# Graph network with attention, MLP and relational message-passing layers

A Trainium2 kernel in raw Bass, and a series of changes to it. Each change is traced through the code, then its result is given.

Each layer runs as a table phase, an edge pass and a finish phase; `phase` gives each its own semaphores and ends it with an all-engine barrier. Table phases multiply batches of node features by weights on the Tensor engine, and the sync engine stores the resulting rows to DRAM. The edge pass takes groups of 1024 edges: sync loads indices and operands into rings of four slots, GpSimd gathers table rows, Vector builds one-hot matrices and edge values, Scalar applies activations, and Tensor sums the messages into PSUM by one-hot matmuls. Vector then adds each sum into a window of `net.acc`. Counting semaphores order the engines against each other, with `depth` setting how far an engine may run ahead on the pipelined fast path and on the serial slow path.

## The inputs

The reference program's inputs, by name, type and shape:

~~~text
x: float32 [6250, 128]
src: int32 [106250]
dst: int32 [106250]
edge_attr_32: float32 [106250, 32]
edge_type_8: int32 [106250]
L0_gnn_coeffs_t: float32 [3]
L0_gnn_lin_weight: float32 [3, 128, 128]
L0_gnn_lin_bias: float32 [3, 128]
L0_gnn_att_src: float32 [3, 1, 4, 32]
L0_gnn_att_dst: float32 [3, 1, 4, 32]
L1_gnn_W1: float32 [160, 256]
L1_gnn_b1: float32 [256]
L1_gnn_g1: float32 [256]
L1_gnn_be1: float32 [256]
L1_gnn_W2: float32 [256, 128]
L1_gnn_b2: float32 [128]
L1_gnn_Wu: float32 [256, 128]
L1_gnn_bu: float32 [128]
L1_gnn_gu: float32 [128]
L1_gnn_beu: float32 [128]
L2_gnn_W: float32 [8, 128, 128]
L2_gnn_bias_term: float32 [8, 128]
L2_gnn_gate_weight: float32 [8, 128, 1]
L2_gnn_gate_bias: float32 [8, 1]
L2_gnn_loop_weight: float32 [128, 128]
L3_gnn_W: float32 [128, 128]
L3_gnn_att_src: float32 [1, 4, 32]
L3_gnn_att_dst: float32 [1, 4, 32]
L3_gnn_bias: float32 [128]
L3_gnn_gamma: float32 [128]
L3_gnn_beta: float32 [128]
~~~

## The kernel

This version passes the check below. Parts that the changes do not touch are left out, as marked.

~~~python
import concourse.bass as bass
from concourse import mybir
import numpy as np
from collections import namedtuple
from contextlib import ExitStack, contextmanager
F32 = mybir.dt.float32
I32 = mybir.dt.int32
ALU = mybir.AluOpType
ACT = mybir.ActivationFunctionType
AX = mybir.AxisListType
MAX_OVER_PARTITIONS = bass.bass_isa.ReduceOp.max
P = 128
F = 128
H = 4
C = F // H
HID = 2 * F
ED = 32
R = 8
T = 8
GE = T * P
RING = 4
TAB = 136
ONE, AS = F, F + 1
SUMS = AS + H
EPS = 1e-5
SOFTMAX_EPS = 1e-16
SLOPE = 0.2
SPREAD = 40.0
RSQRT_SEED = 0x5F3759DF
# ... lines 30 to 38 left out
def wait(eng, sem, value):
    if isinstance(value, int) and value <= 0:
        return
    eng.wait_ge(sem, value)
# ... lines 43 to 65 left out
class Net:
    def __init__(self, nc, ctx, sh, ins, out):
        self.nc, self.ctx, self.sh, self.ins, self.out = nc, ctx, sh, ins, out
        self.phases = 0
        def sb(name, shape, dt=F32):
            return ctx.enter_context(nc.sbuf_tensor(name, shape, dt))
# ... lines 72 to 87 left out
        def dram(name, shape, dt=F32):
            return nc.dram_tensor(name, shape, dt, kind="Internal").ap()
# ... lines 90 to 95 left out
def phase(net, names, rings=()):
    nc = net.nc
    net.phases += 1
    tag = f"_{net.phases}"
    sems = {n: nc.alloc_semaphore(n + tag) for n in names}
    for n in rings:
        sems[n] = [nc.alloc_semaphore(f"{n}{i}{tag}") for i in range(RING)]
    handles = []
    for s in sems.values():
        handles += s if isinstance(s, list) else [s]
    with ExitStack() as ctx:
        def sb(name, shape, dt=F32):
            return ctx.enter_context(nc.sbuf_tensor(name + tag, shape, dt))
        def ps(name, shape):
            return ctx.enter_context(nc.psum_tensor(name + tag, shape, F32))
        scope = namedtuple("Scope", ["sb", "ps", "block"] + list(sems))
        with nc.Block() as block:
            yield scope(sb, ps, block, **sems)
    nc.clear_and_free_semaphores(handles)
    nc.all_engine_barrier()
def spread(ap, shape):
    return ap.broadcast_to(shape)
def tiled(ap, n, width):
    return ap.unsqueeze(2).broadcast_to([P, n, width])
def over_tiles(ap, n, width):
    return ap.unsqueeze(1).broadcast_to([P, n, width])
# ... lines 122 to 151 left out
def prepare(net):
# ... lines 153 to 156 left out
    with phase(net, names) as s:
# ... lines 158 to 182 left out
        LOADS = 20
# ... lines 184 to 273 left out
        def _(pool):
            pool.wait_ge(s.flag_max, 1)
            nc.gpsimd.partition_all_reduce(worst_all[:, :], worst[:, 0:1], P, MAX_OVER_PARTITIONS).then_inc(s.flag_row, 1)
        @s.block.tensor
        def _(pe):
            pe.wait_ge(s.combined, 1)
            nc.tensor.transpose(pt[:, 0, :], wo[:, 0, :], net.ident[:, :])
            nc.tensor.transpose(pt[:, 1, :], wi[:, :], net.ident[:, :]).then_inc(s.turned, 1)
            pe.wait_ge(s.turned_copied, 1)
            nc.tensor.matmul(pf[:, 0:2 * H], wo[:, 0, :], fold[:, 0, :], start=True, stop=True)
            nc.tensor.matmul(pf[:, 16:16 + 2 * H], wo[:, 1, :], fold[:, 1, :], start=True, stop=True)
            nc.tensor.matmul(pf[0:1, 64:64 + 2 * H], bcol[:, :], fold[:, 0, :], start=True, stop=True).then_inc(s.folded, 1)
            pe.wait_ge(s.checked, 1)
            nc.tensor.matmul(pb[:, 0:sh.NG], net.ones_row[:, :], base_row[:, :], start=True, stop=True).then_inc(s.check_copied, 1)
def gat_tables(net, layer, keep_self):
    nc, sh = net.nc, net.sh
    names = ["x_staged", "x_turned", "xt_ready", "product", "evacuated", "stored",
             "bound", "bound_all", "adc_done", "adc_stored", "zero_done", "sp_passed"]
    with phase(net, names) as s:
        xb = s.sb("xb", [P, sh.NB, F])
        xt = s.sb("xt", [P, sh.NB, P])
        tab = s.sb("tab", [P, sh.NB, TAB])
        most = s.sb("most", [P, H])
        part = s.sb("part", [P, H])
# ... lines 298 to 305 left out
        def _(act):
            with act.Fori(0, sh.NBATCH) as i:
                wait(act, s.x_turned, i)
                nc.scalar.copy(xb[:, :, :], net.x[:, bass.ds(i * sh.NB, sh.NB), :]).then_inc(s.x_staged, 1)
                act.wait_ge(s.x_turned, i + 1)
                wait(act, s.product, i)
                nc.scalar.copy(xt[:, :, :], px[:, 0:sh.NB, :]).then_inc(s.xt_ready, 1)
        @s.block.tensor
        def _(pe):
            with pe.Fori(0, sh.NBATCH) as i:
                pe.wait_ge(s.x_staged, i + 1)
                wait(pe, s.xt_ready, i)
                for t in range(sh.NB):
                    last = nc.tensor.transpose(px[:, t, :], xb[:, t, :], net.ident[:, :])
                last.then_inc(s.x_turned, 1)
                pe.wait_ge(s.xt_ready, i + 1)
                wait(pe, s.evacuated, i)
                for t in range(sh.NB):
                    nc.tensor.matmul(ph[:, t, 0:TAB + 1], xt[:, t, :], w[:, :], start=True, stop=False)
                    last = nc.tensor.matmul(ph[:, t, 0:TAB + 1], net.ones_row[:, :], row[:, :], start=False, stop=True)
                last.then_inc(s.product, 1)
        @s.block.vector
        def _(dve):
# ... lines 329 to 331 left out
            with dve.Fori(0, sh.NBATCH) as i:
                dve.wait_ge(s.product, i + 1)
                wait(dve, s.stored, i * 16)
                nc.vector.tensor_copy(tab[:, :, 0:SUMS], ph[:, 0:sh.NB, 0:SUMS])
                nc.vector.tensor_copy(net.adc[:, bass.ds(i * sh.NB, sh.NB), 0:H], ph[:, 0:sh.NB, SUMS:SUMS + H])
# ... lines 337 to 341 left out
                nc.vector.tensor_tensor(most[:, :], most[:, :], part[:, :], ALU.max)
                dve.drain().then_inc(s.evacuated, 1)
            dve.drain().then_inc(s.bound, 1)
            nc.vector.memset(zeros[:, :], 0.0)
            dve.drain().then_inc(s.zero_done, 1)
            dve.wait_ge(s.bound_all, 1)
            nc.vector.tensor_tensor(work[:, :, :], net.adc[:, :, 0:H], over_tiles(most_all[:, :], sh.NT, H), ALU.add)
            dve.drain()
            nc.vector.scalar_tensor_tensor(net.adc[:, :, H:2 * H], work[:, :, :], SLOPE, work[:, :, :], ALU.mult, ALU.max)
            dve.drain().then_inc(s.adc_done, 1)
        @s.block.gpsimd
        def _(pool):
            nc.gpsimd.memset(net.acc[:, 0, :], 0.0)
            nc.gpsimd.memset(net.den[:, :], 0.0)
            pool.wait_ge(s.bound, 1)
            nc.gpsimd.partition_all_reduce(most_all[:, :], most[:, :], P, MAX_OVER_PARTITIONS).then_inc(s.bound_all, 1)
        @s.block.sync
        def _(sp):
            with sp.Fori(0, sh.NBATCH) as i:
                sp.wait_ge(s.evacuated, i + 1)
                sp.sem_inc(s.sp_passed, 1)
                sp.dma_start(table[:, bass.ds(i * sh.NB, sh.NB), :], tab[:, :, :]).then_inc(s.stored, 16)
            sp.wait_ge(s.zero_done, 1)
            sp.dma_start(net.adc_table[sh.NP:sh.NW, :], zeros[:, :]).then_inc(s.adc_stored, 16)
            sp.wait_ge(s.adc_done, 1)
            sp.dma_start(net.adc_table[0:sh.NP, :].rearrange("(t p) c -> p t c", p=P), net.adc[:, :, :]).then_inc(s.adc_stored, 16)
            sp.wait_ge(s.stored, sh.NBATCH * 16)
            sp.wait_ge(s.adc_stored, 32)
def pick(eng, net, program):
    if net.only is not None:
        program(net.only)
        return
    fits = eng.value_load(net.fits[0:1, 0:1], min_val=0, max_val=1)
    with eng.If(fits == 1):
        program(True)
    with eng.Else():
        program(False)
def window(eng, net, st, fast):
    if not fast:
        return st.base
    return eng.value_load(net.base_i[0:1, bass.ds(st.group, 1)], min_val=0, max_val=net.sh.NP - 1)
def base_column(net, st, fast):
    table = net.fast_base if fast else net.slow_base
    return table[:, bass.ds(st.col, 1)]
def edge_pass(net, kind):
# ... lines 387 to 392 left out
    rings = ["index_in", "operands_in", "gathered"]
    with phase(net, names, rings) as s:
        idx = s.sb("idx", [P, RING, T], I32)
        dsts = s.sb("dsts", [P, RING, T], I32)
        rows = s.sb("rows", [P, RING, T, width])
        reld = s.sb("reld", [P, 2, T])
        hot = s.sb("hot", [P, RING, T, P])
        if gat:
            drow = s.sb("drow", [P, RING, GE], I32)
            adw = s.sb("adw", [P, RING, 2 * H])
            hot_t = s.sb("hot_t", [P, 2, GE])
            iota_base = s.sb("iota_base", [P, 2])
            z = s.sb("z", [P, 2, T * H])
# ... lines 406 to 410 left out
        if mlp:
            eat = s.sb("eat", [ED, RING, GE])
            w1e = s.sb("w1e", [ED, HID])
            w1em = s.sb("w1em", [ED, 1])
            gamma = s.sb("gamma", [P, HID])
            beta = s.sb("beta", [P, HID])
            junk = s.sb("junk", [P, T, HID])
            stats = s.sb("stats", [P, 2, 4, T])
            p_pre = [s.ps(f"p_pre{k}", [P, T // 2, HID]) for k in range(2)]
            p_sum = [s.ps(f"p_sum{k}", [P, 2, P]) for k in range(2)]
        if rel:
            p_sum = [s.ps(f"p_sum{k}", [P, 512]) for k in range(2)]
        table = net.gat_table if gat else net.mlp_table if mlp else net.rel_table
        indices = net.rel_index if rel else a["src_cols"]
        def depth(fast, k):
            return k if fast else 1
        @s.block.sync
        def _(sp):
            def load(st, fast):
                ring = depth(fast, RING)
                wait(sp, s.onehot, st.n - ring + 1)
                if gat:
                    wait(sp, s.turned_onehot, st.n - ring + 1)
                    wait(sp, s.adc_gathered, st.n - ring + 1)
                if mlp:
                    wait(sp, s.summed, st.n - ring + 1)
                wait(sp, s.gathered[st.slot], st.visit * 16 * T)
                sp.sem_inc(s.sp_passed, 1)
                sp.dma_start(idx[:, st.slot, :], indices[bass.ds(st.group, 1), :, :].rearrange("g p t -> p (g t)")).then_inc(s.index_in[st.slot], 16)
                sp.dma_start(dsts[:, st.slot, :], a["dst_cols"][bass.ds(st.group, 1), :, :].rearrange("g p t -> p (g t)")).then_inc(s.operands_in[st.slot], 16)
                if gat:
                    first = window(sp, net, st, fast)
# ... lines 443 to 446 left out
            if mlp:
                sp.dma_start(w1e[:, :], a["L1_gnn_W1"][F:F + ED, :]).then_inc(s.weights_in, 16)
                sp.dma_start(gamma[:, :], a["L1_gnn_g1"].partition_broadcast(P)).then_inc(s.weights_in, 16)
                sp.dma_start(beta[:, :], a["L1_gnn_be1"].partition_broadcast(P)).then_inc(s.weights_in, 16)
            pick(sp, net, lambda fast: drive(sp, sh, [(lambda st: load(st, fast), 0)], fast))
        operands = 48 if gat else 32 if mlp else 16
        @s.block.gpsimd
        def _(pool):
            def gather(st, fast):
                pool.wait_ge(s.index_in[st.slot], (st.visit + 1) * 16)
                wait(pool, s.summed, st.n - depth(fast, RING) + 1)
                pool.sem_inc(s.pool_passed, 1)
                for t in range(T):
                    pool.indirect_dma_start(
                        out=rows[:, st.slot, t, :], out_offset=None, in_=table[:, :],
                        in_offset=bass.IndirectOffsetOnAxis(ap=idx[:, st.slot, t:t + 1], axis=0),
                    ).then_inc(s.gathered[st.slot], 16)
            pick(pool, net, lambda fast: drive(pool, sh, [(lambda st: gather(st, fast), 0)], fast))
        @s.block.vector
        def _(dve):
            def one_hot(st, fast):
                k = st.slot % 2
                dve.wait_ge(s.operands_in[st.slot], (st.visit + 1) * operands)
                wait(dve, s.summed, st.n - depth(fast, RING) + 1)
                nc.vector.tensor_scalar(reld[:, k, :], dsts[:, st.slot, :], base_column(net, st, fast), None, ALU.subtract)
                dve.drain()
                nc.vector.tensor_tensor(hot[:, st.slot, :, :], tiled(reld[:, k, :], T, P), over_tiles(net.iota_row[:, :], T, P), ALU.is_equal).then_inc(s.onehot, 1)
                if gat:
                    wait(dve, s.adc_gathered, st.n - depth(fast, 2) + 1)
                    nc.vector.tensor_tensor(iota_base[:, k:k + 1], net.iota_col[:, :], base_column(net, st, fast), ALU.add)
                    dve.drain()
                    nc.vector.tensor_scalar(hot_t[:, k, :], drow[:, st.slot, :], iota_base[:, k:k + 1], None, ALU.is_equal).then_inc(s.turned_onehot, 1)
            def logits(st, fast):
                k = st.slot % 2
                dve.wait_ge(s.adc_gathered, st.n + 1)
                dve.wait_ge(s.gathered[st.slot], (st.visit + 1) * 16 * T)
                wait(dve, s.weights_ready, st.n - depth(fast, 2) + 1)
                zk = z[:, k, :].rearrange("p (t h) -> p t h", h=H)
                z2k = z2[:, k, :].rearrange("p (t h) -> p t h", h=H)
# ... lines 486 to 490 left out
                dve.drain()
                nc.vector.tensor_scalar(z[:, k, :], z[:, k, :], 0.0, None, ALU.min).then_inc(s.logits, 1)
            def weigh(st, fast):
                dve.wait_ge(s.weights_ready, st.n + 1)
                hr = rows[:, st.slot, :, 0:F].rearrange("p t (h c) -> p t h c", c=C)
                wt = rows[:, st.slot, :, AS:AS + H].unsqueeze(3).broadcast_to([P, T, H, C])
                nc.vector.tensor_tensor(hr, hr, wt, ALU.mult).then_inc(s.messages, 1)
            def pre(st, fast):
                k = st.slot % 2
                dve.wait_ge(s.gathered[st.slot], (st.visit + 1) * 16 * T)
                for half in range(2):
                    dve.wait_ge(s.edge_product, 2 * st.n + half + 1)
                    tt = slice(half * T // 2, (half + 1) * T // 2)
                    nc.vector.tensor_tensor(rows[:, st.slot, tt, :], rows[:, st.slot, tt, :], p_pre[half][:, :, :], ALU.add).then_inc(s.pre, 1)
            def scale(st, fast):
                k = st.slot % 2
                dve.wait_ge(s.squared, st.n + 1)
                var, y, work, half = (stats[:, k, j, :] for j in range(4))
                nc.vector.tensor_scalar(var, var, 1.0 / HID, EPS, ALU.mult, ALU.add)
                dve.drain()
                rsqrt(nc, y, work, var, half)
                for t in range(T):
                    nc.vector.scalar_tensor_tensor(rows[:, st.slot, t, :], rows[:, st.slot, t, :], stats[:, k, 1, t:t + 1], gamma[:, :], ALU.mult, ALU.mult)
                dve.drain()
                nc.vector.tensor_tensor(rows[:, st.slot, :, :], rows[:, st.slot, :, :], over_tiles(beta[:, :], T, HID), ALU.add).then_inc(s.scaled, 1)
            def add(st, fast):
                k = st.slot % 2
                first = window(dve, net, st, fast)
                if gat:
                    dve.wait_ge(s.sums_turned, st.n + 1)
                    part, dpart = net.acc[:, 0, bass.ds(first, P)], net.den[:, bass.ds(first, P)]
                    nc.vector.tensor_tensor(part, part, p_turn[k][:, 0:P], ALU.add)
                    nc.vector.tensor_tensor(dpart, dpart, p_turn[k][0:1 + H, P:2 * P], ALU.add)
                elif mlp:
                    dve.wait_ge(s.summed, st.n + 1)
                    part = net.acc[:, :, bass.ds(first, P)]
                    nc.vector.tensor_tensor(part, part, p_sum[k][:, :, :], ALU.add)
                else:
                    dve.wait_ge(s.summed, st.n + 1)
                    part = net.acc[:, 0, bass.ds(first, P)]
                    nc.vector.tensor_tensor(part, part, p_sum[k][:, 0:P], ALU.add)
# ... lines 532 to 540 left out
            dve.drain().then_inc(s.always, 1)
            def program(fast):
                def of(stage):
                    return lambda st: stage(st, fast)
                if gat:
                    stages = [(of(logits), 1), (of(one_hot), 0), (of(weigh), 1), (of(add), 2)]
                    if not fast:
                        stages = [(of(one_hot), 0), (of(logits), 0), (of(weigh), 0), (of(add), 0)]
                elif mlp:
                    stages = [(of(one_hot), 0), (of(pre), 0), (of(scale), 1), (of(add), 2)]
                    if not fast:
                        stages = [(of(one_hot), 0), (of(pre), 0), (of(scale), 0), (of(add), 0)]
                else:
                    stages = [(of(one_hot), 0), (of(add), 1)]
                drive(dve, sh, stages, fast)
            pick(dve, net, program)
        @s.block.scalar
        def _(act):
            def weights(st, fast):
                k = st.slot % 2
                act.wait_ge(s.logits, st.n + 1)
                nc.scalar.activation(rows[:, st.slot, :, AS:AS + H], z[:, k, :].rearrange("p (t h) -> p t h", h=H), ACT.Exp).then_inc(s.weights_ready, 1)
            def copy_sums(st, fast):
                k = st.slot % 2
                act.wait_ge(s.summed, st.n + 1)
                wait(act, s.sums_turned, st.n - depth(fast, 2) + 1)
                nc.scalar.copy(sums[:, k, :], p_sum[k][:, 0:SUMS]).then_inc(s.sums_copied, 1)
            def square(st, fast):
                k = st.slot % 2
                wait(act, s.scaled, st.n - depth(fast, 2) + 1)
                act.wait_ge(s.pre, 2 * st.n + 2)
                for t in range(T):
                    nc.scalar.activation(junk[:, t, :], rows[:, st.slot, t, :], ACT.Square, accum_out=stats[:, k, 0, t:t + 1])
                act.drain().then_inc(s.squared, 1)
            def gelu(st, fast):
                k = st.slot % 2
                act.wait_ge(s.scaled, st.n + 1)
                nc.scalar.activation(rows[:, st.slot, :, :], rows[:, st.slot, :, :], ACT.Gelu).then_inc(s.hidden, 1)
            def program(fast):
                def of(stage):
                    return lambda st: stage(st, fast)
                if gat:
                    stages = [(of(weights), 1), (of(copy_sums), 1)]
                else:
                    stages = [(of(square), 0), (of(gelu), 1 if fast else 0)]
                drive(act, sh, stages, fast)
            if not rel:
                pick(act, net, program)
        @s.block.tensor
        def _(pe):
            def spread_adc(st, fast):
                k = st.slot % 2
                pe.wait_ge(s.turned_onehot, st.n + 1)
                pe.wait_ge(s.operands_in[st.slot], (st.visit + 1) * operands)
                wait(pe, s.logits, st.n - depth(fast, 2) + 1)
                for t in range(T):
                    last = nc.tensor.matmul(p_adc[k][:, t, 0:2 * H], hot_t[:, k, t * P:(t + 1) * P], adw[:, st.slot, :], start=True, stop=True)
                last.then_inc(s.adc_gathered, 1)
            def edges(st, fast):
                pe.wait_ge(s.operands_in[st.slot], (st.visit + 1) * operands)
                for half in range(2):
                    wait(pe, s.pre, 2 * st.n - 1 + half if fast else 2 * st.n)
                    for j in range(T // 2):
                        t = half * (T // 2) + j
                        last = nc.tensor.matmul(p_pre[half][:, j, :], eat[:, st.slot, t * P:(t + 1) * P], w1e[:, :], start=True, stop=True)
                    last.then_inc(s.edge_product, 1)
            def add_up(st, fast):
                k = st.slot % 2
                if gat:
                    pe.wait_ge(s.messages, st.n + 1)
                    wait(pe, s.sums_copied, st.n - depth(fast, 2) + 1)
                    for t in range(T):
                        last = nc.tensor.matmul(p_sum[k][:, 0:SUMS], hot[:, st.slot, t, :], rows[:, st.slot, t, 0:SUMS], start=(t == 0), stop=(t == T - 1))
                elif mlp:
                    pe.wait_ge(s.hidden, st.n + 1)
                    wait(pe, s.added, st.n - depth(fast, 2) + 1)
                    for b in range(2):
                        for t in range(T):
                            last = nc.tensor.matmul(p_sum[k][:, b, :], rows[:, st.slot, t, b * F:(b + 1) * F], hot[:, st.slot, t, :], start=(t == 0), stop=(t == T - 1))
                else:
                    pe.wait_ge(s.onehot, st.n + 1)
                    pe.wait_ge(s.gathered[st.slot], (st.visit + 1) * 16 * T)
                    wait(pe, s.added, st.n - depth(fast, 2) + 1)
                    for t in range(T):
                        last = nc.tensor.matmul(p_sum[k][:, 0:P], rows[:, st.slot, t, :], hot[:, st.slot, t, :], start=(t == 0), stop=(t == T - 1))
                last.then_inc(s.summed, 1)
            def turn(st, fast):
                k = st.slot % 2
                pe.wait_ge(s.sums_copied, st.n + 1)
                wait(pe, s.added, st.n - depth(fast, 2) + 1)
                nc.tensor.transpose(p_turn[k][:, 0:P], sums[:, k, 0:F], net.ident[:, :])
                nc.tensor.transpose(p_turn[k][0:1 + H, P:2 * P], sums[:, k, ONE:SUMS], net.ident[:, :]).then_inc(s.sums_turned, 1)
            def program(fast):
                def of(stage):
                    return lambda st: stage(st, fast)
                if gat:
                    stages = [(of(turn), 2), (of(spread_adc), 0), (of(add_up), 1)]
                    if not fast:
                        stages = [(of(spread_adc), 0), (of(add_up), 0), (of(turn), 0)]
                elif mlp:
                    stages = [(of(edges), 0), (of(add_up), 1 if fast else 0)]
                else:
                    stages = [(of(add_up), 0)]
                drive(pe, sh, stages, fast)
            pe.wait_ge(s.always, 1)
            pick(pe, net, program)
def gat_finish(net, last):
    nc, sh, a = net.nc, net.sh, net.ins
    names = ["vec_in", "staged", "turned", "used", "e_logits", "e_ready", "done", "stored", "sp_passed"]
    with phase(net, names) as s:
        accb = s.sb("accb", [P, sh.NB, P])
        denb = s.sb("denb", [1 + H, sh.NB, P])
        o = s.sb("o", [P, sh.NB, F])
        sq = s.sb("sq", [P, sh.NB, F])
        stats = s.sb("stats", [P, 5, sh.NB])
# ... lines 656 to 662 left out
        def _(sp):
            if not last:
                return
            for k, name in enumerate(("bias", "gamma", "beta")):
                sp.dma_start(vec[:, k, :], a[f"L3_gnn_{name}"].partition_broadcast(P)).then_inc(s.vec_in, 16)
            with sp.Fori(0, sh.NBATCH) as i:
                sp.wait_ge(s.done, i + 1)
                sp.sem_inc(s.sp_passed, 1)
                sp.dma_start(out[:, bass.ds(i * sh.NB, sh.NB), :], net.x[:, bass.ds(i * sh.NB, sh.NB), :]).then_inc(s.stored, 16)
            sp.wait_ge(s.stored, sh.NBATCH * 16)
        @s.block.scalar
        def _(act):
            with act.Fori(0, sh.NBATCH) as i:
                wait(act, s.turned, i)
                nc.scalar.copy(accb[:, :, :], net.acc[:, 0, bass.ds(i * sh.BN, sh.BN)].rearrange("p (t n) -> p t n", n=P))
                nc.scalar.copy(denb[:, :, :], net.den[:, bass.ds(i * sh.BN, sh.BN)].rearrange("p (t n) -> p t n", n=P))
                act.drain().then_inc(s.staged, 1)
                if last:
                    act.wait_ge(s.e_logits, i + 1)
                    nc.scalar.activation(e[:, :, :], e[:, :, :], ACT.Exp).then_inc(s.e_ready, 1)
        @s.block.tensor
        def _(pe):
            with pe.Fori(0, sh.NBATCH) as i:
                pe.wait_ge(s.staged, i + 1)
                wait(pe, s.used, i)
                for t in range(sh.NB):
                    nc.tensor.transpose(pa[:, t, :], accb[:, t, :], net.ident[:, :])
                    end = nc.tensor.transpose(pd[:, t, 0:1 + H], denb[:, t, :], net.ident[0:1 + H, 0:1 + H])
                end.then_inc(s.turned, 1)
        @s.block.vector
        def _(dve):
            if last:
                dve.wait_ge(s.vec_in, 48)
            with dve.Fori(0, sh.NBATCH) as i:
                tiles = bass.ds(i * sh.NB, sh.NB)
# ... lines 698 to 724 left out
                else:
                    nc.vector.tensor_tensor(by_head(o[:, :, :]), by_head(pa[:, 0:nb, :]), per_head(e[:, :, :]), ALU.mult)
                dve.drain().then_inc(s.used, 1)
                if last:
                    nc.vector.tensor_tensor(o[:, :, :], o[:, :, :], over_tiles(vec[:, 0, :], nb, F), ALU.add)
# ... lines 730 to 738 left out
                    nc.vector.tensor_tensor(o[:, :, :], o[:, :, :], net.x[:, tiles, :], ALU.add)
                dve.drain()
                layer_norm(nc, net.x[:, tiles, :], o[:, :, :], sq[:, :, :], stats, nb)
                dve.drain().then_inc(s.done, 1)
def mlp_tables(net):
    nc, sh, a = net.nc, net.sh, net.ins
    names = ["w_in", "w_done", "x_staged", "x_turned", "xt_ready", "product", "evacuated", "stored",
             "sp_passed"]
    with phase(net, names) as s:
        w = s.sb("w1x", [P, HID])
        b = s.sb("b1", [1, HID])
        m = s.sb("w_mean", [P, 2])
        xb = s.sb("xb", [P, sh.NB, F])
        xt = s.sb("xt", [P, sh.NB, P])
# ... lines 753 to 757 left out
        def _(pool):
            nc.gpsimd.memset(net.acc[:, 0, :], 0.0)
            nc.gpsimd.memset(net.acc[:, 1, :], 0.0)
        @s.block.scalar
        def _(act):
            with act.Fori(0, sh.NBATCH) as i:
                wait(act, s.x_turned, i)
                nc.scalar.copy(xb[:, :, :], net.x[:, bass.ds(i * sh.NB, sh.NB), :]).then_inc(s.x_staged, 1)
                act.wait_ge(s.x_turned, i + 1)
                wait(act, s.product, i)
                nc.scalar.copy(xt[:, :, :], px[:, 0:sh.NB, :]).then_inc(s.xt_ready, 1)
        @s.block.tensor
        def _(pe):
            pe.wait_ge(s.w_done, 1)
            with pe.Fori(0, sh.NBATCH) as i:
                pe.wait_ge(s.x_staged, i + 1)
                wait(pe, s.xt_ready, i)
                for t in range(sh.NB):
                    last = nc.tensor.transpose(px[:, t, :], xb[:, t, :], net.ident[:, :])
                last.then_inc(s.x_turned, 1)
                pe.wait_ge(s.xt_ready, i + 1)
                wait(pe, s.evacuated, i)
                for t in range(sh.NB):
                    nc.tensor.matmul(ph[:, t, :], xt[:, t, :], w[:, :], start=True, stop=False)
                    last = nc.tensor.matmul(ph[:, t, :], net.ones_row[:, :], b[:, :], start=False, stop=True)
                last.then_inc(s.product, 1)
        @s.block.vector
        def _(dve):
            dve.wait_ge(s.w_in, 32)
            nc.vector.tensor_reduce(m[:, 0:1], w[:, :], AX.X, ALU.add)
            nc.vector.tensor_reduce(m[0:1, 1:2], b[:, :], AX.X, ALU.add)
            dve.drain()
            nc.vector.tensor_scalar(m[:, 0:1], m[:, 0:1], -1.0 / HID, None, ALU.mult)
            nc.vector.tensor_scalar(m[0:1, 1:2], m[0:1, 1:2], -1.0 / HID, None, ALU.mult)
            dve.drain()
            nc.vector.tensor_scalar(w[:, :], w[:, :], m[:, 0:1], None, ALU.add)
            nc.vector.tensor_scalar(b[:, :], b[:, :], m[0:1, 1:2], None, ALU.add)
            dve.drain().then_inc(s.w_done, 1)
            with dve.Fori(0, sh.NBATCH) as i:
                dve.wait_ge(s.product, i + 1)
                wait(dve, s.stored, i * 16)
                nc.vector.tensor_copy(tab[:, :, :], ph[:, 0:sh.NB, :]).then_inc(s.evacuated, 1)
        @s.block.sync
        def _(sp):
            sp.dma_start(w[:, :], a["L1_gnn_W1"][0:F, :]).then_inc(s.w_in, 16)
            sp.dma_start(b[:, :], a["L1_gnn_b1"].unsqueeze(0)).then_inc(s.w_in, 16)
            with sp.Fori(0, sh.NBATCH) as i:
                sp.wait_ge(s.evacuated, i + 1)
                sp.sem_inc(s.sp_passed, 1)
                sp.dma_start(table[:, bass.ds(i * sh.NB, sh.NB), :], tab[:, :, :]).then_inc(s.stored, 16)
            sp.wait_ge(s.stored, sh.NBATCH * 16)
def mlp_finish(net):
    nc, sh, a = net.nc, net.sh, net.ins
    names = ["w_in", "b2_zero", "x_staged", "x_turned", "xt_ready", "agg", "agg_ready", "product", "read",
             "normed", "activated"]
    with phase(net, names) as s:
# ... lines 814 to 830 left out
        def _(sp):
            sp.wait_ge(s.b2_zero, 1)
            for to, of in [(w2[:, :, :], a["L1_gnn_W2"].rearrange("(k p) o -> p k o", p=P)),
                           (b2[0:1, :], a["L1_gnn_b2"].unsqueeze(0)),
                           (wu[:, :, :], a["L1_gnn_Wu"].rearrange("(k p) o -> p k o", p=P)),
                           (bu[:, :], a["L1_gnn_bu"].unsqueeze(0)),
                           (vec[:, 0, :], a["L1_gnn_gu"].partition_broadcast(P)),
                           (vec[:, 1, :], a["L1_gnn_beu"].partition_broadcast(P))]:
                sp.dma_start(to, of).then_inc(s.w_in, 16)
        @s.block.scalar
        def _(act):
            with act.Fori(0, sh.NBATCH) as i:
                wait(act, s.x_turned, i)
                nc.scalar.copy(xb[:, :, :], net.x[:, bass.ds(i * sh.NB, sh.NB), :]).then_inc(s.x_staged, 1)
                act.wait_ge(s.x_turned, i + 1)
                wait(act, s.product, i)
                nc.scalar.copy(xt[:, :, :], px[:, 0:sh.NB, :]).then_inc(s.xt_ready, 1)
                act.wait_ge(s.agg, i + 1)
                nc.scalar.copy(at[:, :, :], pg[:, :, 0:half]).then_inc(s.agg_ready, 1)
                act.wait_ge(s.normed, i + 1)
                nc.scalar.activation(o[:, :, :], o[:, :, :], ACT.Gelu).then_inc(s.activated, 1)
# ... lines 852 to 876 left out
        def _(dve):
            nb = sh.NB
            nc.vector.memset(b2[:, :], 0.0)
            dve.drain().then_inc(s.b2_zero, 1)
            dve.wait_ge(s.w_in, 96)
            with dve.Fori(0, sh.NBATCH) as i:
                tiles = bass.ds(i * nb, nb)
                dve.wait_ge(s.product, i + 1)
                nc.vector.tensor_copy(o[:, :, :], pu[:, 0:nb, :])
                dve.drain().then_inc(s.read, 1)
# ... lines 887 to 896 left out
                dve.drain()
                layer_norm(nc, net.x[:, tiles, :], o[:, :, :], sq[:, :, :], stats, nb)
                dve.drain()
def rel_tables(net):
    nc, sh, a = net.nc, net.sh, net.ins
    names = ["w_in", "folded", "x_staged", "x_turned", "xt_ready", "product", "scaled", "gate_ready",
             "stored0", "stored1", "sp_passed"]
    with phase(net, names) as s:
        w = s.sb("w", [P, R, F])
        b = s.sb("b", [1, R, F])
        gw = s.sb("gw", [P, R, F])
        wg = s.sb("wg", [P, R])
        bg = s.sb("bg", [1, R])
# ... lines 910 to 922 left out
        def _(pool):
            nc.gpsimd.memset(net.acc[:, 0, :], 0.0)
        @s.block.scalar
        def _(act):
            with act.Fori(0, sh.NBATCH) as i:
                wait(act, s.x_turned, i)
                nc.scalar.copy(xb[:, :, :], net.x[:, bass.ds(i * sh.NB, sh.NB), :]).then_inc(s.x_staged, 1)
                act.wait_ge(s.x_turned, i + 1)
                nc.scalar.copy(xt[:, :, :], px[:, 0:sh.NB, :]).then_inc(s.xt_ready, 1)
                for t in range(sh.NB):
                    act.wait_ge(s.product, i * sh.NB + t + 1)
                    if t >= 2:
                        act.wait_ge(s.scaled, i * sh.NB + t - 1)
                    else:
                        wait(act, s.scaled, i * sh.NB)
                    nc.scalar.activation(gate[:, t % 2, :], pg[t % 2][:, 0:R], ACT.Sigmoid).then_inc(s.gate_ready, 1)
        @s.block.tensor
        def _(pe):
            pe.wait_ge(s.folded, 1)
            with pe.Fori(0, sh.NBATCH) as i:
                pe.wait_ge(s.x_staged, i + 1)
                for t in range(sh.NB):
                    last = nc.tensor.transpose(px[:, t, :], xb[:, t, :], net.ident[:, :])
                last.then_inc(s.x_turned, 1)
                pe.wait_ge(s.xt_ready, i + 1)
                for t in range(sh.NB):
                    k = t % 2
                    if t >= 2:
                        pe.wait_ge(s.scaled, i * sh.NB + t - 1)
                    else:
                        wait(pe, s.scaled, i * sh.NB)
                    for q in range(2):
                        four = slice(4 * q, 4 * q + 4)
                        out = ph[k][:, four, :].rearrange("p r f -> p (r f)")
                        nc.tensor.matmul(out, xt[:, t, :], w[:, four, :].rearrange("p r f -> p (r f)"), start=True, stop=False)
                        nc.tensor.matmul(out, net.ones_row[:, :], b[:, four, :].rearrange("p r f -> p (r f)"), start=False, stop=True)
                    nc.tensor.matmul(pg[k][:, 0:R], xt[:, t, :], wg[:, :], start=True, stop=False)
                    nc.tensor.matmul(pg[k][:, 0:R], net.ones_row[:, :], bg[:, :], start=False, stop=True).then_inc(s.product, 1)
        @s.block.vector
        def _(dve):
            dve.wait_ge(s.w_in, 64)
            nc.vector.tensor_tensor(work[:, :, :], w[:, :, :], gw[:, :, :], ALU.mult)
            dve.drain()
            nc.vector.tensor_reduce(wg[:, :], work[:, :, :], AX.X, ALU.add)
            dve.drain()
            nc.vector.tensor_tensor(work[0:1, :, :], b[:, :, :], gw[0:1, :, :], ALU.mult)
            dve.drain()
            nc.vector.tensor_reduce(bg[:, :], work[0:1, :, :], AX.X, ALU.add)
            dve.drain()
            nc.vector.tensor_tensor(bg[:, :], bg[:, :], gb[:, :], ALU.add)
            dve.drain().then_inc(s.folded, 1)
            with dve.Fori(0, sh.NBATCH) as i:
                for t in range(sh.NB):
                    k = t % 2
                    dve.wait_ge(s.gate_ready, i * sh.NB + t + 1)
                    wait(dve, stored[k], (i * uses[k] + t // 2) * 16)
                    nc.vector.tensor_tensor(tab[:, k, :, :], ph[k][:, :, :], tiled(gate[:, k, :], R, F), ALU.mult).then_inc(s.scaled, 1)
        @s.block.sync
        def _(sp):
            for to, of in [(w[:, :, :], a["L2_gnn_W"].rearrange("r i o -> i r o")),
                           (b[:, :, :], a["L2_gnn_bias_term"].unsqueeze(0)),
                           (gw[:, :, :], a["L2_gnn_gate_weight"].rearrange("r o q -> (r o q)").partition_broadcast(P).rearrange("p (r o) -> p r o", r=R)),
                           (gb[:, :], a["L2_gnn_gate_bias"].rearrange("r q -> (r q)").unsqueeze(0))]:
                sp.dma_start(to, of).then_inc(s.w_in, 16)
            with sp.Fori(0, sh.NBATCH) as i:
                for t in range(sh.NB):
                    sp.wait_ge(s.scaled, i * sh.NB + t + 1)
                    sp.sem_inc(s.sp_passed, 1)
                    sp.dma_start(table[bass.ds(i * sh.NB + t, 1), :, :].rearrange("t p c -> p (t c)"),
                                 tab[:, t % 2, :, :].rearrange("p r f -> p (r f)")).then_inc(stored[t % 2], 16)
            for k in range(2):
                sp.wait_ge(stored[k], sh.NBATCH * uses[k] * 16)
def rel_finish(net):
    nc, sh, a = net.nc, net.sh, net.ins
    names = ["w_in", "x_staged", "x_turned", "xt_ready", "product", "read"]
    with phase(net, names) as s:
# ... lines 999 to 1008 left out
        def _(sp):
            sp.dma_start(lw[:, :], a["L2_gnn_loop_weight"]).then_inc(s.w_in, 16)
        @s.block.scalar
        def _(act):
            with act.Fori(0, sh.NBATCH) as i:
                wait(act, s.product, i)
                nc.scalar.copy(xb[:, :, :], net.x[:, bass.ds(i * sh.NB, sh.NB), :]).then_inc(s.x_staged, 1)
                nc.scalar.copy(ab[:, :, :], net.acc[:, 0, bass.ds(i * sh.BN, sh.BN)].rearrange("p (t n) -> p t n", n=P))
                act.wait_ge(s.x_turned, i + 1)
                nc.scalar.copy(xt[:, :, :], px[:, 0:sh.NB, :])
                act.drain().then_inc(s.xt_ready, 1)
        @s.block.tensor
        def _(pe):
            pe.wait_ge(s.w_in, 16)
            with pe.Fori(0, sh.NBATCH) as i:
                pe.wait_ge(s.x_staged, i + 1)
                for t in range(sh.NB):
                    last = nc.tensor.transpose(px[:, t, :], xb[:, t, :], net.ident[:, :])
                last.then_inc(s.x_turned, 1)
                pe.wait_ge(s.xt_ready, i + 1)
                wait(pe, s.read, i)
                for t in range(sh.NB):
                    nc.tensor.matmul(pu[:, t, :], ab[:, t, :], net.ident[:, :], start=True, stop=False)
                    last = nc.tensor.matmul(pu[:, t, :], xt[:, t, :], lw[:, :], start=False, stop=True)
                last.then_inc(s.product, 1)
        @s.block.vector
        def _(dve):
            nb = sh.NB
            with dve.Fori(0, sh.NBATCH) as i:
                tiles = bass.ds(i * nb, nb)
                dve.wait_ge(s.product, i + 1)
                nc.vector.scalar_tensor_tensor(o[:, :, :], pu[:, 0:nb, :], 0.0, net.x[:, tiles, :], ALU.max, ALU.add)
                dve.drain().then_inc(s.read, 1)
                layer_norm(nc, net.x[:, tiles, :], o[:, :, :], sq[:, :, :], stats, nb)
                dve.drain()
# ... lines 1044 to 1060 left out
WEIGHTS = ["L0_gnn_coeffs_t", "L0_gnn_lin_weight", "L0_gnn_lin_bias", "L0_gnn_att_src", "L0_gnn_att_dst",
# ... lines 1062 to 1064 left out
           "L3_gnn_bias", "L3_gnn_gamma", "L3_gnn_beta"]
def layout(sh, inputs):
    def padded(a, n, fill):
        out = np.full((n,) + a.shape[1:], fill, a.dtype)
        out[:a.shape[0]] = a
        return out
# ... lines 1071 to 1081 left out
    arrays["window_starts"] = np.arange(sh.NT, dtype=np.int32) * P
    arrays["ident"] = np.eye(P, dtype=np.float32)
    arrays["iota"] = np.arange(P, dtype=np.float32)
    arrays["ones"] = np.ones(P, dtype=np.float32)
    arrays["heads"] = np.kron(np.eye(H), np.ones((C, 1))).astype(np.float32)
    return arrays
def program(nc, inputs, only=None):
    sh = shapes_of(inputs["x"].shape[0], inputs["src"].shape[0])
    arrays, aps = {}, {}
    for name, v in layout(sh, inputs).items():
        arrays[f"in_{name}"] = v
        aps[name] = nc.dram_tensor(f"in_{name}", v.shape, mybir.dt.from_np(v.dtype), kind="ExternalInput").ap()
    out = nc.dram_tensor("out", (sh.NP, F), F32, kind="ExternalOutput").ap()
    build(nc, sh, aps, out, only)
    return arrays
def kernel(**inputs):
    import concourse.bacc as bacc
    from concourse.bass_utils import run_bass_kernel_spmd
    nc = bacc.Bacc("TRN2", target_bir_lowering=False, num_devices=1)
    arrays = program(nc, inputs)
    r = run_bass_kernel_spmd(nc, [arrays], core_ids=[0])
    return r.results[0]["out"][:inputs["x"].shape[0]]
~~~

## The check

Each version is built for the chip and then run in the instruction-level simulator with its race detector on. The run must end, and the outputs must be finite and agree with the reference within bounds. A version can fail by a data race (a PSUM bank conflict among them), a semaphore race, a deadlock, NaN or inf, wrong values, a read of memory that it has not written, or a refusal by the build. The simulator fills memory that was never written with NaN and refuses most reads of bytes that still belong to an earlier tile.

## Change 1, to the kernel above

This one passes the check and is taken as given; a later change starts from it.

~~~diff
--- before.py
+++ after.py
@@ -1085,19 +1085,19 @@
     arrays["ones"] = np.ones(P, dtype=np.float32)
     arrays["heads"] = np.kron(np.eye(H), np.ones((C, 1))).astype(np.float32)
     return arrays
-def program(nc, inputs, only=None):
+def program(inputs, only=None):
+    import concourse.bacc as bacc
     sh = shapes_of(inputs["x"].shape[0], inputs["src"].shape[0])
+    nc = bacc.Bacc("TRN2", target_bir_lowering=False, num_devices=1)
     arrays, aps = {}, {}
     for name, v in layout(sh, inputs).items():
         arrays[f"in_{name}"] = v
         aps[name] = nc.dram_tensor(f"in_{name}", v.shape, mybir.dt.from_np(v.dtype), kind="ExternalInput").ap()
     out = nc.dram_tensor("out", (sh.NP, F), F32, kind="ExternalOutput").ap()
     build(nc, sh, aps, out, only)
-    return arrays
+    return nc, arrays
 def kernel(**inputs):
-    import concourse.bacc as bacc
     from concourse.bass_utils import run_bass_kernel_spmd
-    nc = bacc.Bacc("TRN2", target_bir_lowering=False, num_devices=1)
-    arrays = program(nc, inputs)
+    nc, arrays = program(inputs)
     r = run_bass_kernel_spmd(nc, [arrays], core_ids=[0])
     return r.results[0]["out"][:inputs["x"].shape[0]]
~~~

## Change 2, on top of change 1

~~~diff
--- before.py
+++ after.py
@@ -396,7 +396,7 @@
         dsts = s.sb("dsts", [P, RING, T], I32)
         rows = s.sb("rows", [P, RING, T, width])
         reld = s.sb("reld", [P, 2, T])
-        hot = s.sb("hot", [P, RING, T, P])
+        hot = s.sb("hot", [P, 2, T, P])
         if gat:
             drow = s.sb("drow", [P, RING, GE], I32)
             adw = s.sb("adw", [P, RING, 2 * H])
@@ -414,7 +414,8 @@
             w1em = s.sb("w1em", [ED, 1])
             gamma = s.sb("gamma", [P, HID])
             beta = s.sb("beta", [P, HID])
-            junk = s.sb("junk", [P, T, HID])
+            v = s.sb("v", [P, 2, T, HID])
+            junk = s.sb("junk", [P, HID])
             stats = s.sb("stats", [P, 2, 4, T])
             p_pre = [s.ps(f"p_pre{k}", [P, T // 2, HID]) for k in range(2)]
             p_sum = [s.ps(f"p_sum{k}", [P, 2, P]) for k in range(2)]
@@ -467,10 +468,10 @@
             def one_hot(st, fast):
                 k = st.slot % 2
                 dve.wait_ge(s.operands_in[st.slot], (st.visit + 1) * operands)
-                wait(dve, s.summed, st.n - depth(fast, RING) + 1)
+                wait(dve, s.summed, st.n - depth(fast, 2) + 1)
                 nc.vector.tensor_scalar(reld[:, k, :], dsts[:, st.slot, :], base_column(net, st, fast), None, ALU.subtract)
                 dve.drain()
-                nc.vector.tensor_tensor(hot[:, st.slot, :, :], tiled(reld[:, k, :], T, P), over_tiles(net.iota_row[:, :], T, P), ALU.is_equal).then_inc(s.onehot, 1)
+                nc.vector.tensor_tensor(hot[:, k, :, :], tiled(reld[:, k, :], T, P), over_tiles(net.iota_row[:, :], T, P), ALU.is_equal).then_inc(s.onehot, 1)
                 if gat:
                     wait(dve, s.adc_gathered, st.n - depth(fast, 2) + 1)
                     nc.vector.tensor_tensor(iota_base[:, k:k + 1], net.iota_col[:, :], base_column(net, st, fast), ALU.add)
@@ -498,10 +499,11 @@
             def pre(st, fast):
                 k = st.slot % 2
                 dve.wait_ge(s.gathered[st.slot], (st.visit + 1) * 16 * T)
+                wait(dve, s.summed, st.n - depth(fast, 2) + 1)
                 for half in range(2):
                     dve.wait_ge(s.edge_product, 2 * st.n + half + 1)
                     tt = slice(half * T // 2, (half + 1) * T // 2)
-                    nc.vector.tensor_tensor(rows[:, st.slot, tt, :], rows[:, st.slot, tt, :], p_pre[half][:, :, :], ALU.add).then_inc(s.pre, 1)
+                    nc.vector.tensor_tensor(v[:, k, tt, :], rows[:, st.slot, tt, :], p_pre[half][:, :, :], ALU.add).then_inc(s.pre, 1)
             def scale(st, fast):
                 k = st.slot % 2
                 dve.wait_ge(s.squared, st.n + 1)
@@ -510,9 +512,9 @@
                 dve.drain()
                 rsqrt(nc, y, work, var, half)
                 for t in range(T):
-                    nc.vector.scalar_tensor_tensor(rows[:, st.slot, t, :], rows[:, st.slot, t, :], stats[:, k, 1, t:t + 1], gamma[:, :], ALU.mult, ALU.mult)
-                dve.drain()
-                nc.vector.tensor_tensor(rows[:, st.slot, :, :], rows[:, st.slot, :, :], over_tiles(beta[:, :], T, HID), ALU.add).then_inc(s.scaled, 1)
+                    nc.vector.scalar_tensor_tensor(v[:, k, t, :], v[:, k, t, :], stats[:, k, 1, t:t + 1], gamma[:, :], ALU.mult, ALU.mult)
+                dve.drain()
+                nc.vector.tensor_tensor(v[:, k, :, :], v[:, k, :, :], over_tiles(beta[:, :], T, HID), ALU.add).then_inc(s.scaled, 1)
             def add(st, fast):
                 k = st.slot % 2
                 first = window(dve, net, st, fast)
@@ -570,19 +572,22 @@
                 wait(act, s.scaled, st.n - depth(fast, 2) + 1)
                 act.wait_ge(s.pre, 2 * st.n + 2)
                 for t in range(T):
-                    nc.scalar.activation(junk[:, t, :], rows[:, st.slot, t, :], ACT.Square, accum_out=stats[:, k, 0, t:t + 1])
+                    last = nc.scalar.activation(junk[:, :], v[:, k, t, :], ACT.Square, accum_out=stats[:, k, 0, t:t + 1])
+                    act.drain()
                 act.drain().then_inc(s.squared, 1)
             def gelu(st, fast):
                 k = st.slot % 2
                 act.wait_ge(s.scaled, st.n + 1)
-                nc.scalar.activation(rows[:, st.slot, :, :], rows[:, st.slot, :, :], ACT.Gelu).then_inc(s.hidden, 1)
+                nc.scalar.activation(v[:, k, :, :], v[:, k, :, :], ACT.Gelu).then_inc(s.hidden, 1)
             def program(fast):
                 def of(stage):
                     return lambda st: stage(st, fast)
                 if gat:
                     stages = [(of(weights), 1), (of(copy_sums), 1)]
                 else:
-                    stages = [(of(square), 0), (of(gelu), 1 if fast else 0)]
+                    stages = [(of(gelu), 1), (of(square), 0)]
+                    if not fast:
+                        stages = [(of(square), 0), (of(gelu), 0)]
                 drive(act, sh, stages, fast)
             if not rel:
                 pick(act, net, program)
@@ -610,19 +615,19 @@
                     pe.wait_ge(s.messages, st.n + 1)
                     wait(pe, s.sums_copied, st.n - depth(fast, 2) + 1)
                     for t in range(T):
-                        last = nc.tensor.matmul(p_sum[k][:, 0:SUMS], hot[:, st.slot, t, :], rows[:, st.slot, t, 0:SUMS], start=(t == 0), stop=(t == T - 1))
+                        last = nc.tensor.matmul(p_sum[k][:, 0:SUMS], hot[:, k, t, :], rows[:, st.slot, t, 0:SUMS], start=(t == 0), stop=(t == T - 1))
                 elif mlp:
                     pe.wait_ge(s.hidden, st.n + 1)
                     wait(pe, s.added, st.n - depth(fast, 2) + 1)
                     for b in range(2):
                         for t in range(T):
-                            last = nc.tensor.matmul(p_sum[k][:, b, :], rows[:, st.slot, t, b * F:(b + 1) * F], hot[:, st.slot, t, :], start=(t == 0), stop=(t == T - 1))
+                            last = nc.tensor.matmul(p_sum[k][:, b, :], v[:, k, t, b * F:(b + 1) * F], hot[:, k, t, :], start=(t == 0), stop=(t == T - 1))
                 else:
                     pe.wait_ge(s.onehot, st.n + 1)
                     pe.wait_ge(s.gathered[st.slot], (st.visit + 1) * 16 * T)
                     wait(pe, s.added, st.n - depth(fast, 2) + 1)
                     for t in range(T):
-                        last = nc.tensor.matmul(p_sum[k][:, 0:P], rows[:, st.slot, t, :], hot[:, st.slot, t, :], start=(t == 0), stop=(t == T - 1))
+                        last = nc.tensor.matmul(p_sum[k][:, 0:P], rows[:, st.slot, t, :], hot[:, k, t, :], start=(t == 0), stop=(t == T - 1))
                 last.then_inc(s.summed, 1)
             def turn(st, fast):
                 k = st.slot % 2
~~~

The change gives `hot` two slots, moves the MLP edge values from `rows` into a two-slot `v`, shrinks `junk` to one row and reorders the Scalar engine's MLP stages. Two things are to be checked: whether every reader of a `hot` or `v` slot has finished before `one_hot` or `pre` rewrites it, and whether the waits on `summed`, `scaled` and `hidden` can all be met under the new stage orders.

On the fast path `depth(fast, 2)` is 2, so `one_hot` of group n waits for `summed` at n - 1. Each `add_up` adds one on its last matmul, so that count covers groups 0 to n - 2. Slot `k` last served group n - 2; group n - 1 uses the other. `pre` repeats the wait before writing `v[:, k, tt, :]`. Since `add_up` waited for `hidden`, `gelu` for `scaled` and `scale` for `squared`, every user of that `v` slot has ended. The slow path waits for n. `act.drain()` separates the writes of `junk`.

Reading the second entry of each stage pair as its lag, Vector step n needs `add_up` of n - 2, in Tensor step n - 1 for GAT and MLP and in step n - 2 for the relational layer. For MLP that needs `gelu` of n - 2, first in Scalar step n - 1, which needs `scale` of n - 2 in Vector step n - 1. `square` of n needs `pre` of n and `scale` of n - 2. For GAT, `add_up` of n - 2 needs `weigh` in Vector step n - 1. Each chain leads to earlier work, so no wait closes a circle.

Verdict: it passes the check.

Result: the version passed the check.

## Change 3, to the kernel above

~~~diff
--- before.py
+++ after.py
@@ -610,7 +610,7 @@
                     pe.wait_ge(s.messages, st.n + 1)
                     wait(pe, s.sums_copied, st.n - depth(fast, 2) + 1)
                     for t in range(T):
-                        last = nc.tensor.matmul(p_sum[k][:, 0:SUMS], hot[:, st.slot, t, :], rows[:, st.slot, t, 0:SUMS], start=(t == 0), stop=(t == T - 1))
+                        last = nc.tensor.matmul(p_sum[k][:, 0:SUMS], hot[:, k, t, :], rows[:, st.slot, t, 0:SUMS], start=(t == 0), stop=(t == T - 1))
                 elif mlp:
                     pe.wait_ge(s.hidden, st.n + 1)
                     wait(pe, s.added, st.n - depth(fast, 2) + 1)
~~~

The change makes the GAT branch of `add_up` index `hot` with `k`, which is `st.slot % 2`, in place of `st.slot`. Two things are to be checked: whether `hot[:, k, t, :]` holds the one-hot matrix that `one_hot` wrote for the group whose `rows` are multiplied, and whether the waits before the matmuls order that read against every write of the same `hot` slot.

`hot` has `RING` = 4 slots, and `one_hot` writes `hot[:, st.slot, :, :]`. For group 2, `st.slot` is 2 and `k` is 0, so `add_up` multiplies the `rows` of slot 2 by slot 0 of `hot`, which `one_hot` filled for group 0. Groups in slots 2 and 3 are thus summed under another group's destinations.

Slot 0 is next written by `one_hot` of group 4. Its wait is `summed` at 4 - 4 + 1 = 1, which covers `add_up` of group 0 alone. On the fast path Vector runs `logits` of group 3 just before it, and that waits for `adc_gathered` at 4, the end of `spread_adc` of group 3. Tensor's list places `spread_adc` of 3 ahead of `add_up` of 2. Vector is therefore released while the matmuls of group 2 may still be reading slot 0, and the `is_equal` write goes into it: a data race. It arises while the kernel runs, before any comparison could meet the wrong sums.

Verdict: it fails with a data race.

Result: the version failed with a data race.

~~~text
RaceCondition: Single-core race (core 0)
WRITE(hot_3) without proper synchronization with prior op READ(hot_3) which is PE instruction #206, but this WRITE is only synchronized with PE instructions through #205.
Prior Instruction I-1557 :  PE Matmult wait:S[sums_copied_3]>=1 out=[dt.float32@p_sum0_3_set:[[512, 128], [1, 133]]] in=[dt.float32@rows_3_set+2176:[[4352, 128], [1, 133]], dt.float32@hot_3_set:[[4096, 128], [1, 128]]] start_tensor_calc=True stop_tensor_calc=False tile_size=(128, 128) tile_position=(0, 0) 
Current Instruction I-1079 : DVE TensorTensor out=[dt.float32@hot_3_set:[[4096, 128], [1, 1024]]] in=[dt.float32@reld_3_set:[[16, 128], [1, 8], [0, 128]], dt.float32@iota_row_set:[[128, 128], [0, 8], [1, 128]]] op=AluOpType.is_equal  update:S[onehot_3]++1
~~~

## Change 4, on top of change 2

~~~diff
--- before.py
+++ after.py
@@ -288,7 +288,7 @@
 def gat_tables(net, layer, keep_self):
     nc, sh = net.nc, net.sh
     names = ["x_staged", "x_turned", "xt_ready", "product", "evacuated", "stored",
-             "bound", "bound_all", "adc_done", "adc_stored", "zero_done", "sp_passed"]
+             "bound", "bound_all", "adc_done", "adc_stored", "zero_done"]
     with phase(net, names) as s:
         xb = s.sb("xb", [P, sh.NB, F])
         xt = s.sb("xt", [P, sh.NB, P])
@@ -359,7 +359,6 @@
         def _(sp):
             with sp.Fori(0, sh.NBATCH) as i:
                 sp.wait_ge(s.evacuated, i + 1)
-                sp.sem_inc(s.sp_passed, 1)
                 sp.dma_start(table[:, bass.ds(i * sh.NB, sh.NB), :], tab[:, :, :]).then_inc(s.stored, 16)
             sp.wait_ge(s.zero_done, 1)
             sp.dma_start(net.adc_table[sh.NP:sh.NW, :], zeros[:, :]).then_inc(s.adc_stored, 16)
@@ -434,7 +433,7 @@
                     wait(sp, s.turned_onehot, st.n - ring + 1)
                     wait(sp, s.adc_gathered, st.n - ring + 1)
                 if mlp:
-                    wait(sp, s.summed, st.n - ring + 1)
+                    wait(sp, s.edge_product, 2 * (st.n - ring + 1))
                 wait(sp, s.gathered[st.slot], st.visit * 16 * T)
                 sp.sem_inc(s.sp_passed, 1)
                 sp.dma_start(idx[:, st.slot, :], indices[bass.ds(st.group, 1), :, :].rearrange("g p t -> p (g t)")).then_inc(s.index_in[st.slot], 16)
@@ -672,7 +671,6 @@
                 sp.dma_start(vec[:, k, :], a[f"L3_gnn_{name}"].partition_broadcast(P)).then_inc(s.vec_in, 16)
             with sp.Fori(0, sh.NBATCH) as i:
                 sp.wait_ge(s.done, i + 1)
-                sp.sem_inc(s.sp_passed, 1)
                 sp.dma_start(out[:, bass.ds(i * sh.NB, sh.NB), :], net.x[:, bass.ds(i * sh.NB, sh.NB), :]).then_inc(s.stored, 16)
             sp.wait_ge(s.stored, sh.NBATCH * 16)
         @s.block.scalar
@@ -747,8 +745,7 @@
                 dve.drain().then_inc(s.done, 1)
 def mlp_tables(net):
     nc, sh, a = net.nc, net.sh, net.ins
-    names = ["w_in", "w_done", "x_staged", "x_turned", "xt_ready", "product", "evacuated", "stored",
-             "sp_passed"]
+    names = ["w_in", "w_done", "x_staged", "x_turned", "xt_ready", "product", "evacuated", "stored"]
     with phase(net, names) as s:
         w = s.sb("w1x", [P, HID])
         b = s.sb("b1", [1, HID])
@@ -808,7 +805,6 @@
             sp.dma_start(b[:, :], a["L1_gnn_b1"].unsqueeze(0)).then_inc(s.w_in, 16)
             with sp.Fori(0, sh.NBATCH) as i:
                 sp.wait_ge(s.evacuated, i + 1)
-                sp.sem_inc(s.sp_passed, 1)
                 sp.dma_start(table[:, bass.ds(i * sh.NB, sh.NB), :], tab[:, :, :]).then_inc(s.stored, 16)
             sp.wait_ge(s.stored, sh.NBATCH * 16)
 def mlp_finish(net):
@@ -905,7 +901,7 @@
 def rel_tables(net):
     nc, sh, a = net.nc, net.sh, net.ins
     names = ["w_in", "folded", "x_staged", "x_turned", "xt_ready", "product", "scaled", "gate_ready",
-             "stored0", "stored1", "sp_passed"]
+             "stored0", "stored1"]
     with phase(net, names) as s:
         w = s.sb("w", [P, R, F])
         b = s.sb("b", [1, R, F])
@@ -992,7 +988,6 @@
             with sp.Fori(0, sh.NBATCH) as i:
                 for t in range(sh.NB):
                     sp.wait_ge(s.scaled, i * sh.NB + t + 1)
-                    sp.sem_inc(s.sp_passed, 1)
                     sp.dma_start(table[bass.ds(i * sh.NB + t, 1), :, :].rearrange("t p c -> p (t c)"),
                                  tab[:, t % 2, :, :].rearrange("p r f -> p (r f)")).then_inc(stored[t % 2], 16)
             for k in range(2):
~~~

The change makes the MLP `load` wait on `edge_product` instead of `summed`, and removes the `sp_passed` increments from four table and finish phases. Two things are to be checked: whether the remaining semaphores order every store in those phases against the writes of its source buffer, and whether the awaited `edge_product` count means that all reads of the reloaded `eat` slot have ended.

In `gat_tables` and `mlp_tables`, Vector fills `tab` after `wait(dve, s.stored, i * 16)`, and `evacuated` rises once the batch is written. Store i waits for `evacuated` at i + 1, so one store is in flight and `tab` is rewritten only after it lands. In `rel_tables` slot `t % 2` has its own semaphore: the multiply waits for `(i * uses[k] + t // 2) * 16` on `stored[k]`, and the store waits for `scaled` at `i * sh.NB + t + 1`. In `gat_finish` store i follows `dve.drain().then_inc(s.done, 1)` and reads its own batch of `net.x`; `stored` is awaited only at its total. The other two stores of `gat_tables` wait for `zero_done` and `adc_done`, each raised by a drain after the writes. Every store is ordered without `sp_passed`.

`edges` increments `edge_product` on the last of four matmuls in each half, two per group, and matmuls complete in program order. Fast `load` of group n awaits 2 * (n - 3), both halves through group n - 4, whose `eat` slot it refills: group 5 awaits 4, the end of group 1. Slow `load` awaits 2 * n, through group n - 1. The reads of the slot have ended in both cases.

Verdict: it passes the check.

Result: the version passed the check.
